# A change to a kernel

A Trainium2 kernel in raw Bass. Each change is traced through the code before it is run; then its result is given, and at the end why.

## The inputs

The reference program's inputs, by name, type and shape:

~~~text
x: float32 [3125, 128]
src: int32 [50000]
dst: int32 [50000]
edge_type_64: int32 [50000]
edge_weight1: float32 [50000, 1]
L0_gnn_W_in: float32 [128, 64]
L0_gnn_b_in: float32 [64]
L0_gnn_W_out: float32 [64, 128]
L0_gnn_b_out: float32 [128]
L1_gnn_weight: float32 [16, 128, 128]
L1_gnn_w_comp: float32 [64, 16]
L1_gnn_h_bias: float32 [128]
L1_gnn_loop_weight: float32 [128, 128]
~~~

## The kernel

This version passes the check below. Parts that the changes do not touch are left out, as marked.

~~~python
from contextlib import ExitStack
import numpy as np
import concourse.bass as bass
from concourse import mybir
F32 = mybir.dt.float32
BF16 = mybir.dt.bfloat16
I32 = mybir.dt.int32
I16 = mybir.dt.int16
U16 = mybir.dt.uint16
ALU = mybir.AluOpType
ACT = mybir.ActivationFunctionType
AX = mybir.AxisListType
ds = bass.ds
P = 128
N = 3125
E = 50000
FEAT = 128
HID = 64
BASES = 16
TYPES = 64
LAYERS = 3
EPS = 1e-5
NG = -(-N // P)
NPAD = NG * P
NT = -(-E // P)
TAIL = E - (NT - 1) * P
TC = -(-NT // P)
WIN = 16
WPG = P // WIN
NW = NG * WPG
HI = P // WIN
LO = NPAD // HI
S = NT + NW - 1
U = 10
TURNS = S // U
HALF = S // 2
RING = 4
FAR = 60000
CCH = 8
CHALF = CCH * P // 2
CBUF = 4
GCH = 16
GRING = 2 * GCH
BATCH = 5
NB = NG // BATCH
PC0 = 11
CT_TURNS = -(-NT // CCH)
H_TURNS = -(-NG // 4)
PART = 3 * HID
AT = 320
SLOT = 256
def tiles_view(flat, c0, c1):
    return flat[c0 * P * P:c1 * P * P].rearrange("(c t e) -> t c e", t=P, e=P)
def build(nc, x, src, dst, etype, norm, W_in, b_in, W_out, b_out, weight, w_comp, h_bias, loop_w, out):
    assert TURNS * U == S
    ctx = ExitStack()
    with ctx:
        def sb(name, shape, dt):
            return ctx.enter_context(nc.sbuf_tensor(name, shape, dt))
        def sem(name):
            return ctx.enter_context(nc.semaphore(name))
        coef_dram = nc.dram_tensor("coef_dram", (P, CT_TURNS * CCH * BASES), F32, kind="Internal").ap()
        h2_dram = nc.dram_tensor("h2_dram", (NPAD, FEAT), F32, kind="Internal").ap()
        CT = sb("CT", [P, NG, NPAD], BF16)
        u0 = sb("u0", [P, NG, PART], BF16)
        ohbuf = sb("ohbuf", [P, U * (P + LO)], BF16)
        acc = sb("acc", [P, NG, HID], F32)
        stage = sb("stage", [P, RING, LO], BF16)
        keyP = sb("keyP", [P, S], F32)
        loP = sb("loP", [P, S], F32)
        dlP = sb("dlP", [P, S], F32)
        src_col = sb("src_col", [P, NT], I32)
        iota16 = sb("iota16", [P, LO], I16)
        ident = sb("ident", [P, P], F32)
# ... lines 75 to 77 left out
        small = sb("small", [P, 8, NG], F32)
# ... lines 79 to 92 left out
        cbuf = cbuf.rearrange("p (b e) -> p b e", b=CBUF)
        ps = ctx.enter_context(nc.psum_tensor("ps", [P, 8, 512], F32))
        psf = ps[:, :, :].rearrange("p b n -> p (b n)")
        late = CT[:, :, :].rearrange("p g n -> p (g n)").bitcast(F32)
        at = [0]
        def carve(n):
            at[0] += n
            assert at[0] <= late.shape[1]
            return late[:, at[0] - n:at[0]]
# ... lines 102 to 127 left out
        x_sb = carve(NG * FEAT).rearrange("p (g f) -> p g f", g=NG)
        hT = carve(2 * 4 * P).rearrange("p (b n) -> p b n", b=2)
        stats = carve(NG * 6).rearrange("p (g k) -> p g k", g=NG)
        mv = carve(NG * 2).rearrange("p (g k) -> p g k", g=NG)
# ... lines 132 to 134 left out
        after = CT[:, :, :].rearrange("p g n -> p (g n)").bitcast(F32)
        at2 = [0]
        def carve2(n):
            at2[0] += n
            assert at2[0] <= after.shape[1]
            return after[:, at2[0] - n:at2[0]]
        coef = carve2(NT * BASES).rearrange("p (t b) -> p t b", b=BASES)
        wrel = carve2(BASES * FEAT).rearrange("p (b o) -> p b o", b=BASES)
        loopw = carve2(FEAT)
        hb = carve2(1)
        wout = carve2(FEAT)[0:HID]
        bout = carve2(FEAT)
        x2 = carve2(NG * FEAT).rearrange("p (g f) -> p g f", g=NG)
        xb = carve2(NG * FEAT).rearrange("p (g f) -> p g f", g=NG)
        h2 = carve2(NG * FEAT).rearrange("p (g f) -> p g f", g=NG)
        relu_out = carve2(NPAD)
        fT = carve2(BATCH * P)[0:HID]
        h2T = carve2(NPAD)
        stats2 = carve2(NG * 6).rearrange("p (g k) -> p g k", g=NG)
        mv2 = carve2(NG * 2).rearrange("p (g k) -> p g k", g=NG)
        gring = carve2(GRING * FEAT).rearrange("p (r f) -> p r f", r=GRING)
        gpair = carve2(U * FEAT).rearrange("p (u f) -> p u f", u=U)
        kpair = carve2(U * WIN * BASES).rearrange("p (u d b) -> p u d b", u=U, b=BASES)
# ... lines 158 to 164 left out
        dve_c = sem("dve_c")
# ... lines 166 to 176 left out
        coef_st = sem("coef_st")
# ... lines 178 to 182 left out
        u_ready = sem("u_ready")
        prop_done = sem("prop_done")
        prop_read = sem("prop_read")
        fin_pe = sem("fin_pe")
        fin_dve = sem("fin_dve")
        fin_act = sem("fin_act")
        fin_pool = sem("fin_pool")
        h2_st = sem("h2_st")
        ld_two = sem("ld_two")
        ld_coef = sem("ld_coef")
        g_in = [sem(f"g_in{i}") for i in range(GRING)]
        gathered = sem("gathered")
        slots2 = sem("slots2")
        pair_in = sem("pair_in")
# ... lines 197 to 204 left out
        def _(sp):
            sp.wait_ge(pool_c, 5)
            full = TC - 1
            rest = NT - 1 - full * P
            for row, flat in ((dst_i, dst), (src_i, src), (norm_f, norm)):
                sp.dma_start(row[:, 0:full, :], tiles_view(flat, 0, full)).then_inc(ld_edge, 16)
                sp.dma_start(row[0:rest, full, :],
                             flat[full * P * P:(NT - 1) * P].rearrange("(t e) -> t e", e=P)).then_inc(ld_edge, 16)
                sp.dma_start(row[rest:rest + 1, full, 0:TAIL],
                             flat[(NT - 1) * P:E].rearrange("(t e) -> t e", t=1)).then_inc(ld_edge, 16)
            sp.dma_start(x_sb[:, 0:NG - 1, :], x[0:(NG - 1) * P].rearrange("(g p) f -> p g f", p=P)).then_inc(ld_x, 16)
            sp.dma_start(x_sb[0:N - (NG - 1) * P, NG - 1, :], x[(NG - 1) * P:N]).then_inc(ld_x, 16)
            sp.dma_start(win_sb[:], W_in).then_inc(ld_par, 16)
            sp.dma_start(bin_sb[:], b_in.unsqueeze(0).broadcast_to([P, HID])).then_inc(ld_par, 16)
            for h in range(2):
                sp.dma_start(wc_sb[h * TYPES:(h + 1) * TYPES, h, :], w_comp).then_inc(ld_par, 16)
            with sp.Fori(0, NG) as g:
                for j in range(WPG):
                    sp.wait_ge(staged, g * WPG + (j + 1))
                    sp.dma_start(CT[WIN * j:WIN * (j + 1), ds(g, 1), :].rearrange("d a (h l) -> d (a h) l", h=HI),
                                 stage[:, j % RING, :]).then_inc(ct_in[j % RING], 16)
            sp.wait_ge(prop_done, LAYERS * NG)
            sp.dma_start(xb[:, 0:NG - 1, :], x[0:(NG - 1) * P].rearrange("(g p) f -> p g f", p=P)).then_inc(ld_two, 16)
            sp.wait_ge(fin_pool, 1)
            sp.dma_start(xb[0:N - (NG - 1) * P, NG - 1, :], x[(NG - 1) * P:N]).then_inc(ld_two, 16)
            sp.dma_start(wout[:], W_out).then_inc(ld_two, 16)
            sp.dma_start(bout[:], b_out.unsqueeze(0).broadcast_to([P, FEAT])).then_inc(ld_two, 16)
            sp.dma_start(loopw[:], loop_w).then_inc(ld_two, 16)
            sp.dma_start(hb[:], h_bias.unsqueeze(1)).then_inc(ld_two, 16)
            sp.dma_start(wrel[:], weight.rearrange("b i o -> i b o")).then_inc(ld_two, 16)
            sp.wait_ge(coef_st, 16 * CT_TURNS)
            sp.dma_start(coef[:], coef_dram[:, 0:NT * BASES]).then_inc(ld_coef, 16)
            for b in range(NB):
                sp.wait_ge(fin_act, 4 * b + 3)
                sp.dma_start(h2_dram[b * BATCH * P:(b + 1) * BATCH * P].rearrange("(g p) f -> p g f", p=P),
                             h2[:, b * BATCH:(b + 1) * BATCH, :]).then_inc(h2_st, 16)
            with sp.Fori(0, NT // GRING) as k:
                for i in range(GRING):
                    sp.wait_ge(g_in[i], (k + 1) * 16)
                    sp.sem_inc(gathered, 1)
            for i in range(NT % GRING):
                sp.wait_ge(g_in[i], 16 * (NT // GRING + 1))
                sp.sem_inc(gathered, 1)
            for b in range(NB):
                sp.wait_ge(ogrp, b + 1)
                lo, hi = b * BATCH, (b + 1) * BATCH
                if b < NB - 1:
                    sp.dma_start(out[lo * P:hi * P].rearrange("(g p) f -> p g f", p=P), h2[:, lo:hi, :]).then_inc(ost, 16)
                else:
                    sp.dma_start(out[lo * P:(hi - 1) * P].rearrange("(g p) f -> p g f", p=P),
                                 h2[:, lo:hi - 1, :]).then_inc(ost, 16)
                    sp.dma_start(out[(hi - 1) * P:N], h2[0:N - (hi - 1) * P, hi - 1, :]).then_inc(ost, 16)
            sp.wait_ge(ost, 16 * (NB + 1))
        @block.gpsimd
        def _(pool):
            pool.memset(dst_i[:, TC - 1, :], FAR).then_inc(pool_c, 1)
            pool.memset(src_i[:, TC - 1, :], 0).then_inc(pool_c, 1)
            pool.memset(norm_f[:, TC - 1, :], 0.0).then_inc(pool_c, 1)
            pool.memset(x_sb[:, NG - 1, :], 0.0).then_inc(pool_c, 1)
            pool.memset(wc_sb[:], 0.0).then_inc(pool_c, 1)
            pool.iota(iota_i[:], pattern=[[1, S]], base=0, channel_multiplier=0).then_inc(pool_c, 1)
# ... lines 266 to 273 left out
            def load_types(turn, b):
                lo = turn * (CCH * P)
                span = slice(lo, lo + CCH * P) if isinstance(turn, int) else ds(lo, CCH * P)
                pool.dma_start(cbuf[:, b, :].bitcast(I32),
                               etype[span].rearrange("(h e) -> h e", h=2).unsqueeze(1)
                               .broadcast_to([2, TYPES, CHALF])).then_inc(et_in[b], 16)
            def type_rows(b, loaded):
                pool.wait_ge(et_in[b], loaded)
                pool.sem_inc(passed, 1)
                pool.tensor_scalar(cbuf[:, b, :], cbuf[:, b, :].bitcast(I32), typ[:, 0:1], None,
                                   ALU.is_equal).then_inc(typed, 1)
            def store_coefs(turn):
                pool.wait_ge(coef_cp, turn + 1)
                at = turn * (CCH * BASES)
                span = slice(at, at + CCH * BASES) if isinstance(turn, int) else ds(at, CCH * BASES)
                pool.dma_start(coef_dram[:, span], coef_out[:]).then_inc(coef_st, 16)
# ... lines 290 to 304 left out
            pool.dma_start(cbuf[0:TYPES, 0, :].bitcast(I32), etype[first_edge:first_edge + CHALF].unsqueeze(0)
                           .broadcast_to([TYPES, CHALF])).then_inc(et_in[0], 16)
            rest = E - first_edge - CHALF
            pool.dma_start(cbuf[TYPES:P, 0, 0:rest].bitcast(I32), etype[first_edge + CHALF:E].unsqueeze(0)
                           .broadcast_to([TYPES, rest])).then_inc(et_in[0], 16)
            type_rows(3, loads)
            store_coefs(last - 3)
            type_rows(0, loads + 32)
            for turn in range(last - 2, last + 1):
                store_coefs(turn)
            pool.wait_ge(prop_done, LAYERS * NG)
            pool.memset(xb[:, NG - 1, :], 0.0).then_inc(fin_pool, 1)
            pool.wait_ge(ld_two, 16 * 7)
            pool.tensor_tensor(xb[:, :, :], xb[:, :, :], bout.unsqueeze(1).broadcast_to([P, NG, FEAT]),
                               ALU.add).then_inc(fin_pool, 1)
            pool.wait_ge(h2_st, 16 * NB)
            def gather(k, half, n, wait):
                if wait:
                    pool.load(reg_t, tab_tile[0:1, ds(k * GCH - GCH, 1)])
                    pool.wait_ge(pair_in, pool.snap(reg_t))
                    pool.sem_inc(passed, 1)
                src_at = ds(k * GCH, n) if not isinstance(k, int) else slice(k * GCH, k * GCH + n)
                pool.tensor_copy(idx_st[:, half, 0:n], src_col[:, src_at]).then_inc(idx_ok, 1)
                pool.wait_ge(idx_ok, k + 1)
                pool.sem_inc(passed, 1)
                for i in range(n):
                    pool.indirect_dma_start(out=gring[:, half * GCH + i, :], out_offset=None, in_=h2_dram,
                                            in_offset=bass.IndirectOffsetOnAxis(ap=idx_st[:, half, i:i + 1], axis=0)
                                            ).then_inc(g_in[half * GCH + i], 16)
            reg_t = pool.alloc_register("tile_pos")
            gather(0, 0, GCH, False)
# ... lines 336 to 341 left out
        def _(dve):
            count = [0]
            def step(ins, wait=True):
                count[0] += 1
                ins.then_inc(dve_c, 1)
                if wait:
                    dve.wait_ge(dve_c, count[0])
# ... lines 349 to 408 left out
                                   None, ALU.mult))
            dve.sem_inc(tables_in, 1)
            dve.wait_ge(ld_x, 32)
            norm_stats(dve, step, x_sb, stats, mv, 0, NG)
            dve.sem_inc(fin_dve, 1)
            dve.wait_ge(act_c, 1)
            norm_scales(dve, step, mv, small, 0, NG)
            dve.sem_inc(fin_dve, 1)
            dve.wait_ge(ld_par, 64)
            for q in range(-(-NG // 4)):
                n = min(4, NG - 4 * q)
                dve.wait_ge(hmul, q + 1)
                dve.tensor_tensor(acc[:, 4 * q:4 * q + n, :],
                                       ps[:, 2 + q % 2, 0:n * HID].rearrange("p (g h) -> p g h", h=HID),
                                       bin_sb[:, :].unsqueeze(1).broadcast_to([P, n, HID]), ALU.add).then_inc(hread, 1)
            dve.wait_ge(hread, H_TURNS)
            dve.sem_inc(setup_over, 1)
            def finish_coefs(c, first=False):
                dve.wait_ge(coef_mm, 1 if first else c + 1)
                if not first:
                    dve.wait_ge(coef_st, c * 16)
                tiles = slice(0, CCH) if first else ds(c * CCH, CCH)
                dve.tensor_tensor(coef_out[:].rearrange("p (t b) -> p t b", b=BASES),
                                  ps[:, 4, 0:CCH * BASES].rearrange("p (t b) -> p t b", b=BASES),
                                  norm_col[:, tiles].unsqueeze(2).broadcast_to([P, CCH, BASES]),
                                  ALU.mult).then_inc(coef_cp, 1)
            def onehots(c, coefs=True):
                first = isinstance(c, int) and c == 0
                for u in range(U):
                    if not first and u % 5 == 0:
                        dve.wait_ge(pairs_done, c * U + (u + 5 - U))
                    s = c * U + u
                    col = slice(s, s + 1) if isinstance(s, int) else ds(s, 1)
                    dve.tensor_scalar(ohA[:, u, :], iota16[:, 0:P], keyP[:, col], None, ALU.is_equal).then_inc(oh_ready, 1)
                    dve.tensor_scalar(ohB[:, u, :], iota16[:], loP[:, col], None, ALU.is_equal).then_inc(oh_ready, 1)
                    if coefs and u == U // 2:
                        finish_coefs(c - 1, isinstance(c, int))
# ... lines 446 to 451 left out
            dve.wait_ge(deg_done, 1)
            deg = ps[:, 7, 0:NG]
            step(dve.tensor_scalar(small[:, 2, :], deg, 1.0, None, ALU.max))
            dve.sem_inc(fin_dve, 1)
            step(dve.tensor_scalar(small[:, 3, :], deg, 0.0, None, ALU.is_gt), False)
            dve.wait_ge(act_c, 2 + NG)
            step(dve.reciprocal(small[:, 4, :], small[:, 4, :]))
            step(dve.tensor_tensor(dis[:], small[:, 4, :], small[:, 3, :], ALU.mult))
            def scaled(k, b):
                return v_tmp[:, k], dis[:, b * BATCH:(b + 1) * BATCH].unsqueeze(2).broadcast_to([P, BATCH, HID])
            def thirds(u, b):
                rows = u[:, b * BATCH:(b + 1) * BATCH, :].rearrange("p g (k h) -> p g k h", k=3)
                v, r = v_tmp[:, 0], v_tmp[:, 1]
                step(dve.tensor_copy(rows[:, :, 0, :], v))
                step(dve.tensor_tensor(r, v, rows[:, :, 0, :], ALU.subtract))
                step(dve.tensor_copy(rows[:, :, 1, :], r))
                step(dve.tensor_tensor(rows[:, :, 2, :], r, rows[:, :, 1, :], ALU.subtract))
                dve.sem_inc(u_ready, 1)
            for b in range(NB):
                v, dis_b = scaled(0, b)
                step(dve.tensor_tensor(v, acc[:, b * BATCH:(b + 1) * BATCH, :], dis_b, ALU.mult))
                thirds(u0, b)
            for layer in range(LAYERS):
                for b in range(NB):
                    got = layer * NB + b
                    dve.wait_ge(prop_done, (got + 1) * BATCH)
                    sums = psf[:, (got % 2) * 1536:(got % 2) * 1536 + BATCH * SLOT].rearrange(
                        "p (g k) -> p g k", k=SLOT)
# ... lines 480 to 488 left out
                    if layer < LAYERS - 1:
                        step(dve.tensor_tensor(v, v, dis_b, ALU.mult))
                        thirds(u1 if layer % 2 == 0 else u0, b)
            dve.wait_ge(dve_c, count[0])
            dve.sem_inc(fin_dve, 1)
            dve.wait_ge(fin_pool, 2)
            for b in range(NB):
                gs = slice(b * BATCH, (b + 1) * BATCH)
                dve.wait_ge(fin_pe, 3 * b + 2)
                step(dve.tensor_tensor(x2[:, gs, :], psf[:, 1024:1024 + BATCH * P].rearrange("p (g f) -> p g f", f=P),
                                       xb[:, gs, :], ALU.add))
                norm_stats(dve, step, x2, stats2, mv2, b * BATCH, (b + 1) * BATCH)
                dve.sem_inc(fin_dve, 1)
                dve.wait_ge(fin_act, 4 * b + 2)
                norm_scales(dve, step, mv2, small, b * BATCH, (b + 1) * BATCH)
                dve.sem_inc(fin_dve, 1)
            dve.wait_ge(ld_coef, 16)
            regs = [dve.alloc_register(f"pair{i}") for i in range(3 * U)]
            iota_w = iota16[:, 0:WIN].unsqueeze(2).broadcast_to([P, WIN, BASES])
            def operands(c, first=False):
                dve.load(regs, tab_dve[0:1, slice(c, c + 1) if isinstance(c, int) else ds(c, 1), :, :]
                         .rearrange("p c k u -> p (c k u)"))
                for u in range(U):
                    if not first and u % 5 == 0:
                        dve.wait_ge(pairs2, c * U + (u + 5 - U))
                    s = c * U + u
                    tile1 = dve.snap(regs[u], min_val=1, max_val=NT)
                    tile = dve.snap(regs[U + u], min_val=0, max_val=NT - 1)
                    slot = dve.snap(regs[2 * U + u], min_val=0, max_val=GRING - 1)
                    dve.wait_ge(gathered, tile1)
                    dve.tensor_copy(gpair[:, u:u + 1, :], gring[:, ds(slot, 1), :]).then_inc(pair_in, 1)
                    col = slice(s, s + 1) if isinstance(s, int) else ds(s, 1)
                    dve.scalar_tensor_tensor(kpair[:, u, :, :], iota_w, dlP[:, col],
                                             coef[:, ds(tile, 1), :].broadcast_to([P, WIN, BASES]),
                                             ALU.is_equal, ALU.mult).then_inc(pair_in, 1)
            operands(0, first=True)
            with dve.Fori(1, TURNS) as c:
                operands(c)
            for b in range(NB):
                gs = slice(b * BATCH, (b + 1) * BATCH)
                dve.wait_ge(tail, b + 1)
                at = (b % 2) * 1024
                dve.tensor_tensor(h2[:, gs, :], x2[:, gs, :],
                                  psf[:, at:at + BATCH * P].rearrange("p (g f) -> p g f", f=P), ALU.add).then_inc(ogrp, 1)
        @block.tensor
        def _(pe):
# ... lines 535 to 580 left out
            def slots(c):
                pe.load(regs, tab_pe[0:1, slice(c, c + 1) if isinstance(c, int) else ds(c, 1), :, :]
                        .rearrange("p c k u -> p (c k u)"))
            def count_pairs(c, b=None, first=False):
                slots(c)
                for u in range(U):
# ... lines 587 to 591 left out
                    pe.matmul(ps[:, ds(slot, 1), 0:LO], ohA[:, u, :], ohB[:, u, :], start=False, stop=True,
                              skip_group_check=True).then_inc(pairs_done, 1)
                    if b is not None and u == U // 2:
                        if not first:
# ... lines 596 to 612 left out
                    last = pe.matmul(ps[:, 7, m:m + 1], CT[:, k, m * P:(m + 1) * P], ones_bf[:, 0:1],
                                     start=(k == 0), stop=(k == NG - 1))
            last.then_inc(deg_done, 1)
            for layer in range(LAYERS):
                u = u0 if layer % 2 == 0 else u1
                pe.wait_ge(u_ready, (layer + 1) * NB)
                for b in range(NB):
                    got = layer * NB + b
                    if got >= 2:
                        pe.wait_ge(prop_read, got - 1)
                    for i in range(BATCH):
                        m = b * BATCH + i
                        at = (got % 2) * 1536 + i * SLOT
                        for k in range(NG):
                            last = pe.matmul(psf[:, at:at + PART], CT[:, k, m * P:(m + 1) * P], u[:, k, :],
                                             start=(k == 0), stop=(k == NG - 1))
                        last.then_inc(prop_done, 1)
            pe.wait_ge(fin_dve, 4)
            pe.wait_ge(ld_two, 16 * 7)
            for b in range(NB):
                for i in range(BATCH):
                    last = pe.transpose(psf[0:HID, i * P:(i + 1) * P], acc[:, b * BATCH + i, :], ident[:])
                last.then_inc(fin_pe, 1)
                pe.wait_ge(fin_act, 4 * b + 1)
                if b:
                    pe.wait_ge(fin_dve, 3 + 2 * b)
                for i in range(BATCH):
                    last = pe.matmul(psf[:, 1024 + i * P:1024 + (i + 1) * P], fT[:, i * P:(i + 1) * P], wout[:],
                                     start=True, stop=True)
                last.then_inc(fin_pe, 1)
                pe.wait_ge(fin_act, 4 * b + 3)
                for i in range(BATCH):
                    last = pe.transpose(psf[:, 2048 + i * P:2048 + (i + 1) * P], h2[:, b * BATCH + i, :], ident[:])
                last.then_inc(fin_pe, 1)
            pe.wait_ge(fin_dve, 4 + 2 * NB)
            pe.wait_ge(fin_act, 4 * NB)
            for r in range(RING):
                pe.matmul(ps[:, r, :], zb, zw, start=True, stop=True).then_inc(slots2, 1)
            greg = [pe.alloc_register(f"grp{i}") for i in range(2)]
            def group_output(g):
                half = g % 2
                pe.wait_ge(zcopied, g * WPG + WPG)
                pe.wait_ge(routed, g + 1)
                bank = ps[:, ds(half + RING, 1), 0:P].rearrange("p a n -> p (a n)")
                for b in range(BASES):
                    rows = zsb[:, ds(half, 1), :, b].rearrange("p a d -> p (a d)")
                    pe.matmul(bank, wrel[:, b, :], rows, start=(b == 0), stop=False)
                pe.matmul(bank, loopw[:], h2T[:, ds(g * P, P)], start=False, stop=True).then_inc(zgrp, 1)
            def sum_pairs(c):
                slots(c)
                for u in range(U):
                    s = c * U + u
                    window1 = pe.snap(regs[u], min_val=1, max_val=NW + 1)
                    slot = pe.snap(regs[U + u], min_val=0, max_val=RING - 1)
                    pe.wait_ge(pair_in, s * 2 + 2)
                    pe.wait_ge(slots2, window1)
                    pe.matmul(ps[:, ds(slot, 1), 0:WIN * BASES], gpair[:, u, :],
                              kpair[:, u, :, :].rearrange("p d b -> p (d b)"), start=False, stop=True,
                              skip_group_check=True).then_inc(pairs2, 1)
            with pe.Fori(0, TURNS) as c:
                sum_pairs(c)
# ... lines 674 to 688 left out
                last.then_inc(tail, 1)
        @block.scalar
        def _(act):
            act.wait_ge(fin_dve, 1)
            act.activation(small[:, 0, :], mv[:, :, 1], ACT.Sqrt).then_inc(act_c, 1)
            act.wait_ge(fin_dve, 2)
            for g in range(NG):
                act.activation(x_sb[:, g, :], x_sb[:, g, :], ACT.Relu, bias=small[:, 1, g:g + 1],
                               scale=small[:, 0, g:g + 1]).then_inc(act_c, 1)
            for q in range(H_TURNS):
                n = min(4, NG - 4 * q)
                act.wait_ge(htrans, q + 1)
                if q >= 2:
                    act.wait_ge(hmul, q - 1)
                act.copy(hT[:, q % 2, 0:n * P], ps[:, q % 2, 0:n * P]).then_inc(hcopied, 1)
            act.wait_ge(tables_in, 3)
            wreg = [act.alloc_register(f"end{i}") for i in range(WPG)]
            def copy_windows(g, first=False):
                act.load(wreg, tab_end[0:1, slice(0, WPG) if first else ds(g * WPG, WPG)])
                for j in range(WPG):
                    act.wait_ge(pairs_done, act.snap(wreg[j], min_val=1, max_val=S))
                    if not (first and j < RING):
                        act.wait_ge(ct_in[j % RING], g * 32 + (16 if j >= RING else 0))
                    act.copy(stage[:, j % RING, :], ps[:, j % RING, 0:LO]).then_inc(staged, 1)
                    act.wait_ge(staged, g * WPG + (j + 1))
                    act.copy(ps[:, j % RING, 0:LO], zeros[:]).then_inc(slots_free, 1)
            copy_windows(0, first=True)
            with act.Fori(1, NG) as g:
                copy_windows(g)
            act.wait_ge(fin_dve, 3)
            act.activation(small[:, 4, :], small[:, 2, :], ACT.Sqrt).then_inc(act_c, 1)
            for b in range(NB):
                act.wait_ge(fin_pe, 3 * b + 1)
                act.mul(fT[:], psf[0:HID, 0:BATCH * P], 1.0 / (LAYERS + 1)).then_inc(fin_act, 1)
                act.wait_ge(fin_dve, 5 + 2 * b)
                gs = slice(b * BATCH, (b + 1) * BATCH)
                act.activation(small[:, 0, gs], mv2[:, gs, 1], ACT.Sqrt).then_inc(fin_act, 1)
                act.wait_ge(fin_dve, 6 + 2 * b)
                for i in range(BATCH):
                    g = b * BATCH + i
                    last = act.activation(h2[:, g, :], x2[:, g, :], ACT.Relu, bias=small[:, 1, g:g + 1],
                                          scale=small[:, 0, g:g + 1])
                    last.then_inc(act_n, 1)
                act.wait_ge(act_n, (b + 1) * BATCH)
                act.sem_inc(fin_act, 1)
                act.wait_ge(fin_pe, 3 * b + 3)
                act.copy(h2T[:, b * BATCH * P:(b + 1) * BATCH * P], psf[:, 2048:2048 + BATCH * P]).then_inc(fin_act, 1)
            act.sem_inc(routed, 2)
            def copy_sums(g, half, wait=True):
                act.load(wreg, tab_end[0:1, ds(g * WPG, WPG) if wait else slice(g * WPG, (g + 1) * WPG)])
                for j in range(WPG):
                    act.wait_ge(pairs2, act.snap(wreg[j], min_val=1, max_val=S))
                    act.copy(zsb[:, half, j * WIN:(j + 1) * WIN, :].rearrange("p d b -> p (d b)"),
                             ps[:, j % RING, 0:WIN * BASES]).then_inc(zcopied, 1)
                    act.wait_ge(zcopied, g * WPG + (j + 1))
                    act.copy(ps[:, j % RING, 0:WIN * BASES], zeros[:, 0:WIN * BASES]).then_inc(slots2, 1)
            def route(g, half):
                act.wait_ge(zgrp, g + 1)
                at = slice(g * P, (g + 1) * P) if isinstance(g, int) else ds(g * P, P)
                act.activation(relu_out[:, at], ps[:, RING + half, 0:P], ACT.Relu, bias=hb[:, 0:1]).then_inc(routed, 1)
            copy_sums(0, 0, False)
            copy_sums(1, 1, False)
# ... lines 751 to 755 left out
            copy_sums(NG - 1, 0, False)
            route(NG - 2, 1)
            route(NG - 1, 0)
def norm_stats(dve, step, rows, stats, mv, lo, hi):
    for g in range(lo, hi):
        step(dve.bn_stats(stats[:, g, :], rows[:, g, :]), g == hi - 1)
    for g in range(lo, hi):
        step(dve.bn_aggr(mv[:, g, :], stats[:, g, :]), g == hi - 1)
    step(dve.tensor_scalar(mv[:, lo:hi, 1], mv[:, lo:hi, 1], EPS, None, ALU.add))
def norm_scales(dve, step, mv, small, lo, hi):
    step(dve.reciprocal(small[:, 0, lo:hi], small[:, 0, lo:hi]))
    step(dve.scalar_tensor_tensor(small[:, 1, lo:hi], mv[:, lo:hi, 0], -1.0, small[:, 0, lo:hi], ALU.mult, ALU.mult))
_ORDER = ("x", "src", "dst", "edge_type_64", "edge_weight1", "L0_gnn_W_in", "L0_gnn_b_in", "L0_gnn_W_out",
          "L0_gnn_b_out", "L1_gnn_weight", "L1_gnn_w_comp", "L1_gnn_h_bias", "L1_gnn_loop_weight")
def kernel(**inputs):
# ... lines 771 to 774 left out
    for name in _ORDER:
# ... lines 776 to 779 left out
        args.append(nc.dram_tensor(name, a.shape, mybir.dt.from_np(a.dtype), kind="ExternalInput").ap())
    out = nc.dram_tensor("out", (N, FEAT), F32, kind="ExternalOutput").ap()
# ... lines 782 to 784 left out
~~~

## The check

Each version is built for the chip and then run in the instruction-level simulator with its race detector on. The run must end, and the outputs must be finite and agree with the reference within bounds. A version can fail by a data race, a semaphore race, a deadlock, NaN or inf, wrong values, a read of memory that it has not written, or a refusal by the build. The simulator fills memory that was never written with NaN and refuses most reads of bytes that still belong to an earlier tile. The race detector takes semaphore waits and drains, with what follows from them, as order. Queue order serves between TensorE's matmuls and transposes, except in the row-tile case below; on another engine it does not order a compute instruction's write after an earlier compute instruction's read, whatever the distance. It also counts as data races, when nothing orders them, two engines on one PSUM bank and 32-partition quadrant, reads included; two matmuls from different row tiles of one tiling mode into one bank and quadrant; and two Pool instructions in which different Q7 cores both read or both write the same 16 partitions, the cores being counted from each operand's start partition. A wait on an engine's compute instruction covers its earlier compute instructions. Most reads of SBUF or PSUM bytes last written under another tensor's name are refused, padding included.

## Change 1, to the kernel above

~~~diff
--- before.py
+++ after.py
@@ -60,14 +60,15 @@
         def sem(name):
             return ctx.enter_context(nc.semaphore(name))
         coef_dram = nc.dram_tensor("coef_dram", (P, CT_TURNS * CCH * BASES), F32, kind="Internal").ap()
+        x2_dram = nc.dram_tensor("x2_dram", (NPAD, FEAT), F32, kind="Internal").ap()
         h2_dram = nc.dram_tensor("h2_dram", (NPAD, FEAT), F32, kind="Internal").ap()
         CT = sb("CT", [P, NG, NPAD], BF16)
         u0 = sb("u0", [P, NG, PART], BF16)
         ohbuf = sb("ohbuf", [P, U * (P + LO)], BF16)
         acc = sb("acc", [P, NG, HID], F32)
         stage = sb("stage", [P, RING, LO], BF16)
-        keyP = sb("keyP", [P, S], F32)
-        loP = sb("loP", [P, S], F32)
+        keys = sb("keys", [P, 2 * S], F32)
+        keyP, loP = keys[:, 0:S], keys[:, S:2 * S]
         dlP = sb("dlP", [P, S], F32)
         src_col = sb("src_col", [P, NT], I32)
         iota16 = sb("iota16", [P, LO], I16)
@@ -93,6 +94,13 @@
         cbuf = cbuf.rearrange("p (b e) -> p b e", b=CBUF)
         ps = ctx.enter_context(nc.psum_tensor("ps", [P, 8, 512], F32))
         psf = ps[:, :, :].rearrange("p b n -> p (b n)")
+        between = ohbuf[:, 0:4 * 2 * BATCH * P].bitcast(F32).rearrange("p (k g f) -> p k g f", k=4, g=BATCH)
+        x2b, h2b = between[:, 0:2], between[:, 2:4]
+        fT = keys[:, 0:(BATCH + 1) // 2 * P]
+        wout = keys[:, BATCH * P:BATCH * P + FEAT]
+        bout = keys[:, BATCH * P + FEAT:BATCH * P + 2 * FEAT]
+        stats2 = keys[:, BATCH * P + 2 * FEAT:BATCH * P + 2 * FEAT + NG * 6].rearrange("p (g k) -> p g k", g=NG)
+        mv2 = keys[:, BATCH * P + 2 * FEAT + NG * 6:BATCH * P + 2 * FEAT + NG * 8].rearrange("p (g k) -> p g k", g=NG)
         late = CT[:, :, :].rearrange("p g n -> p (g n)").bitcast(F32)
         at = [0]
         def carve(n):
@@ -142,16 +150,10 @@
         wrel = carve2(BASES * FEAT).rearrange("p (b o) -> p b o", b=BASES)
         loopw = carve2(FEAT)
         hb = carve2(1)
-        wout = carve2(FEAT)[0:HID]
-        bout = carve2(FEAT)
         x2 = carve2(NG * FEAT).rearrange("p (g f) -> p g f", g=NG)
-        xb = carve2(NG * FEAT).rearrange("p (g f) -> p g f", g=NG)
         h2 = carve2(NG * FEAT).rearrange("p (g f) -> p g f", g=NG)
         relu_out = carve2(NPAD)
-        fT = carve2(BATCH * P)[0:HID]
         h2T = carve2(NPAD)
-        stats2 = carve2(NG * 6).rearrange("p (g k) -> p g k", g=NG)
-        mv2 = carve2(NG * 2).rearrange("p (g k) -> p g k", g=NG)
         gring = carve2(GRING * FEAT).rearrange("p (r f) -> p r f", r=GRING)
         gpair = carve2(U * FEAT).rearrange("p (u f) -> p u f", u=U)
         kpair = carve2(U * WIN * BASES).rearrange("p (u d b) -> p u d b", u=U, b=BASES)
@@ -183,13 +185,30 @@
         u_ready = sem("u_ready")
         prop_done = sem("prop_done")
         prop_read = sem("prop_read")
-        fin_pe = sem("fin_pe")
-        fin_dve = sem("fin_dve")
-        fin_act = sem("fin_act")
-        fin_pool = sem("fin_pool")
-        h2_st = sem("h2_st")
+        norm_made = sem("norm_made")
+        deg_cut = sem("deg_cut")
+        ld_out = sem("ld_out")
+        x_in = [sem(f"x_in{b}") for b in range(2)]
+        biased = sem("biased")
+        acc_done = sem("acc_done")
+        acc_turned = sem("acc_turned")
+        acc_c = sem("acc_c")
+        acc_copied = sem("acc_copied")
+        out_mm = sem("out_mm")
+        x2_added = sem("x2_added")
+        x2_made = sem("x2_made")
+        std_made = sem("std_made")
+        scales_made = sem("scales_made")
+        h2_made = sem("h2_made")
+        x2_st = [sem(f"x2_st{b}") for b in range(2)]
+        h2_st = [sem(f"h2_st{b}") for b in range(2)]
         ld_two = sem("ld_two")
         ld_coef = sem("ld_coef")
+        ld_coefs = sem("ld_coefs")
+        h2_in = sem("h2_in")
+        x2_in = sem("x2_in")
+        h2_turned = sem("h2_turned")
+        h2_copied = sem("h2_copied")
         g_in = [sem(f"g_in{i}") for i in range(GRING)]
         gathered = sem("gathered")
         slots2 = sem("slots2")
@@ -223,21 +242,45 @@
                     sp.wait_ge(staged, g * WPG + (j + 1))
                     sp.dma_start(CT[WIN * j:WIN * (j + 1), ds(g, 1), :].rearrange("d a (h l) -> d (a h) l", h=HI),
                                  stage[:, j % RING, :]).then_inc(ct_in[j % RING], 16)
-            sp.wait_ge(prop_done, LAYERS * NG)
-            sp.dma_start(xb[:, 0:NG - 1, :], x[0:(NG - 1) * P].rearrange("(g p) f -> p g f", p=P)).then_inc(ld_two, 16)
-            sp.wait_ge(fin_pool, 1)
-            sp.dma_start(xb[0:N - (NG - 1) * P, NG - 1, :], x[(NG - 1) * P:N]).then_inc(ld_two, 16)
-            sp.dma_start(wout[:], W_out).then_inc(ld_two, 16)
-            sp.dma_start(bout[:], b_out.unsqueeze(0).broadcast_to([P, FEAT])).then_inc(ld_two, 16)
-            sp.dma_start(loopw[:], loop_w).then_inc(ld_two, 16)
-            sp.dma_start(hb[:], h_bias.unsqueeze(1)).then_inc(ld_two, 16)
-            sp.dma_start(wrel[:], weight.rearrange("b i o -> i b o")).then_inc(ld_two, 16)
-            sp.wait_ge(coef_st, 16 * CT_TURNS)
-            sp.dma_start(coef[:], coef_dram[:, 0:NT * BASES]).then_inc(ld_coef, 16)
+            sp.wait_ge(prop_done, (LAYERS - 1) * NG)
+            for h in range(2):
+                sp.dma_start(wout[h * HID:(h + 1) * HID], W_out).then_inc(ld_out, 16)
+            sp.dma_start(bout, b_out.unsqueeze(0).broadcast_to([P, FEAT])).then_inc(ld_out, 16)
+            def batch_rows(t, b):
+                return t[b * BATCH * P:(b + 1) * BATCH * P].rearrange("(g p) f -> p g f", p=P)
+            def load_x(b):
+                if b < NB - 1:
+                    sp.dma_start(x2b[:, b % 2], batch_rows(x, b)).then_inc(x_in[b % 2], 16)
+                else:
+                    sp.dma_start(x2b[:, b % 2, 0:BATCH - 1, :],
+                                 x[b * BATCH * P:(NG - 1) * P].rearrange("(g p) f -> p g f", p=P)).then_inc(x_in[b % 2], 16)
+                    sp.dma_start(x2b[0:N - (NG - 1) * P, b % 2, BATCH - 1, :], x[(NG - 1) * P:N]).then_inc(x_in[b % 2], 16)
+            load_x(0)
+            load_x(1)
             for b in range(NB):
-                sp.wait_ge(fin_act, 4 * b + 3)
-                sp.dma_start(h2_dram[b * BATCH * P:(b + 1) * BATCH * P].rearrange("(g p) f -> p g f", p=P),
-                             h2[:, b * BATCH:(b + 1) * BATCH, :]).then_inc(h2_st, 16)
+                if b == NB - 2:
+                    sp.wait_ge(prop_done, LAYERS * NG)
+                    sp.dma_start(wrel[:], weight.rearrange("b i o -> i b o")).then_inc(ld_two, 16)
+                    sp.dma_start(loopw[:], loop_w).then_inc(ld_two, 16)
+                    sp.dma_start(hb[:], h_bias.unsqueeze(1)).then_inc(ld_two, 16)
+                    sp.wait_ge(coef_st, 16 * CT_TURNS)
+                    sp.dma_start(coef[:, 0:U, :].rearrange("p t b -> p (t b)"),
+                                 coef_dram[:, 0:U * BASES]).then_inc(ld_coef, 16)
+                sp.wait_ge(x2_made, b + 1)
+                sp.dma_start(batch_rows(x2_dram, b), x2b[:, b % 2]).then_inc(x2_st[b % 2], 16)
+                sp.wait_ge(h2_made, (b + 1) * BATCH)
+                sp.dma_start(batch_rows(h2_dram, b), h2b[:, b % 2]).then_inc(h2_st[b % 2], 16)
+                if b + 2 < NB:
+                    sp.wait_ge(x2_st[b % 2], 16 * (b // 2 + 1))
+                    load_x(b + 2)
+            sp.dma_start(coef[:, U:NT, :].rearrange("p t b -> p (t b)"),
+                         coef_dram[:, U * BASES:NT * BASES]).then_inc(ld_coefs, 16)
+            for b in range(2):
+                sp.wait_ge(h2_st[b], 16 * ((NB + 1 - b) // 2))
+            sp.dma_start(h2[:], h2_dram.rearrange("(g p) f -> p g f", p=P)).then_inc(h2_in, 16)
+            for b in range(2):
+                sp.wait_ge(x2_st[b], 16 * ((NB + 1 - b) // 2))
+            sp.dma_start(x2[:], x2_dram.rearrange("(g p) f -> p g f", p=P)).then_inc(x2_in, 16)
             with sp.Fori(0, NT // GRING) as k:
                 for i in range(GRING):
                     sp.wait_ge(g_in[i], (k + 1) * 16)
@@ -312,12 +355,13 @@
             type_rows(0, loads + 32)
             for turn in range(last - 2, last + 1):
                 store_coefs(turn)
-            pool.wait_ge(prop_done, LAYERS * NG)
-            pool.memset(xb[:, NG - 1, :], 0.0).then_inc(fin_pool, 1)
-            pool.wait_ge(ld_two, 16 * 7)
-            pool.tensor_tensor(xb[:, :, :], xb[:, :, :], bout.unsqueeze(1).broadcast_to([P, NG, FEAT]),
-                               ALU.add).then_inc(fin_pool, 1)
-            pool.wait_ge(h2_st, 16 * NB)
+            pool.wait_ge(ld_out, 48)
+            for b in range(NB):
+                pool.wait_ge(x_in[b % 2], 16 * (b // 2 + 1) + (16 if b == NB - 1 else 0))
+                pool.tensor_tensor(x2b[:, b % 2], x2b[:, b % 2], bout.unsqueeze(1).broadcast_to([P, BATCH, FEAT]),
+                                   ALU.add).then_inc(biased, 1)
+            for b in range(2):
+                pool.wait_ge(h2_st[b], 16 * ((NB + 1 - b) // 2))
             def gather(k, half, n, wait):
                 if wait:
                     pool.load(reg_t, tab_tile[0:1, ds(k * GCH - GCH, 1)])
@@ -409,11 +453,11 @@
                                    None, ALU.mult))
             dve.sem_inc(tables_in, 1)
             dve.wait_ge(ld_x, 32)
-            norm_stats(dve, step, x_sb, stats, mv, 0, NG)
-            dve.sem_inc(fin_dve, 1)
+            norm_stats(dve, step, x_sb, stats, mv, NG)
+            dve.sem_inc(norm_made, 1)
             dve.wait_ge(act_c, 1)
             norm_scales(dve, step, mv, small, 0, NG)
-            dve.sem_inc(fin_dve, 1)
+            dve.sem_inc(norm_made, 1)
             dve.wait_ge(ld_par, 64)
             for q in range(-(-NG // 4)):
                 n = min(4, NG - 4 * q)
@@ -452,7 +496,7 @@
             dve.wait_ge(deg_done, 1)
             deg = ps[:, 7, 0:NG]
             step(dve.tensor_scalar(small[:, 2, :], deg, 1.0, None, ALU.max))
-            dve.sem_inc(fin_dve, 1)
+            dve.sem_inc(deg_cut, 1)
             step(dve.tensor_scalar(small[:, 3, :], deg, 0.0, None, ALU.is_gt), False)
             dve.wait_ge(act_c, 2 + NG)
             step(dve.reciprocal(small[:, 4, :], small[:, 4, :]))
@@ -471,6 +515,20 @@
                 v, dis_b = scaled(0, b)
                 step(dve.tensor_tensor(v, acc[:, b * BATCH:(b + 1) * BATCH, :], dis_b, ALU.mult))
                 thirds(u0, b)
+            def between_blocks(b):
+                dve.wait_ge(out_mm, b + 1)
+                dve.wait_ge(biased, b + 1)
+                rows = x2b[:, b % 2]
+                step(dve.tensor_tensor(rows[:, 0:4, :], ps[:, 7, :].rearrange("p (g f) -> p g f", f=FEAT),
+                                       rows[:, 0:4, :], ALU.add), False)
+                step(dve.tensor_tensor(rows[:, 4, :], ps[:, 6, 384:512], rows[:, 4, :], ALU.add))
+                dve.sem_inc(x2_added, 1)
+                gs = slice(b * BATCH, (b + 1) * BATCH)
+                norm_stats(dve, step, rows, stats2[:, gs, :], mv2[:, gs, :], BATCH)
+                dve.sem_inc(x2_made, 1)
+                dve.wait_ge(std_made, b + 1)
+                norm_scales(dve, step, mv2, small, b * BATCH, (b + 1) * BATCH)
+                dve.sem_inc(scales_made, 1)
             for layer in range(LAYERS):
                 for b in range(NB):
                     got = layer * NB + b
@@ -489,19 +547,12 @@
                     if layer < LAYERS - 1:
                         step(dve.tensor_tensor(v, v, dis_b, ALU.mult))
                         thirds(u1 if layer % 2 == 0 else u0, b)
-            dve.wait_ge(dve_c, count[0])
-            dve.sem_inc(fin_dve, 1)
-            dve.wait_ge(fin_pool, 2)
-            for b in range(NB):
-                gs = slice(b * BATCH, (b + 1) * BATCH)
-                dve.wait_ge(fin_pe, 3 * b + 2)
-                step(dve.tensor_tensor(x2[:, gs, :], psf[:, 1024:1024 + BATCH * P].rearrange("p (g f) -> p g f", f=P),
-                                       xb[:, gs, :], ALU.add))
-                norm_stats(dve, step, x2, stats2, mv2, b * BATCH, (b + 1) * BATCH)
-                dve.sem_inc(fin_dve, 1)
-                dve.wait_ge(fin_act, 4 * b + 2)
-                norm_scales(dve, step, mv2, small, b * BATCH, (b + 1) * BATCH)
-                dve.sem_inc(fin_dve, 1)
+                    else:
+                        dve.wait_ge(dve_c, count[0])
+                        dve.sem_inc(acc_done, 1)
+                        if b:
+                            between_blocks(b - 1)
+            between_blocks(NB - 1)
             dve.wait_ge(ld_coef, 16)
             regs = [dve.alloc_register(f"pair{i}") for i in range(3 * U)]
             iota_w = iota16[:, 0:WIN].unsqueeze(2).broadcast_to([P, WIN, BASES])
@@ -522,8 +573,10 @@
                                              coef[:, ds(tile, 1), :].broadcast_to([P, WIN, BASES]),
                                              ALU.is_equal, ALU.mult).then_inc(pair_in, 1)
             operands(0, first=True)
+            dve.wait_ge(ld_coefs, 16)
             with dve.Fori(1, TURNS) as c:
                 operands(c)
+            dve.wait_ge(x2_in, 16)
             for b in range(NB):
                 gs = slice(b * BATCH, (b + 1) * BATCH)
                 dve.wait_ge(tail, b + 1)
@@ -613,41 +666,68 @@
                     last = pe.matmul(ps[:, 7, m:m + 1], CT[:, k, m * P:(m + 1) * P], ones_bf[:, 0:1],
                                      start=(k == 0), stop=(k == NG - 1))
             last.then_inc(deg_done, 1)
+            def turn_acc(b):
+                pe.wait_ge(acc_done, b + 1)
+                if b:
+                    pe.wait_ge(x2_added, b)
+                for i in range(0, BATCH, 2):
+                    n = min(2, BATCH - i)
+                    rows = acc[:, b * BATCH + i:b * BATCH + i + n, :].rearrange("p g h -> p (g h)")
+                    last = pe.transpose(ps[0:n * HID, 6, i // 2 * P:(i // 2 + 1) * P], rows, ident[:])
+                last.then_inc(acc_turned, 1)
+            def times_w_out(b):
+                pe.wait_ge(acc_copied, b + 1)
+                for i in range(BATCH):
+                    at = 7 * 512 + i * P if i < 4 else 7 * 512 - P
+                    half = slice(i % 2 * HID, (i % 2 + 1) * HID)
+                    last = pe.matmul(psf[:, at:at + P], fT[half, i // 2 * P:(i // 2 + 1) * P], wout[half],
+                                     start=True, stop=True)
+                last.then_inc(out_mm, 1)
             for layer in range(LAYERS):
                 u = u0 if layer % 2 == 0 else u1
-                pe.wait_ge(u_ready, (layer + 1) * NB)
                 for b in range(NB):
                     got = layer * NB + b
                     if got >= 2:
                         pe.wait_ge(prop_read, got - 1)
-                    for i in range(BATCH):
+                    def sums(i, lo, hi):
                         m = b * BATCH + i
                         at = (got % 2) * 1536 + i * SLOT
-                        for k in range(NG):
-                            last = pe.matmul(psf[:, at:at + PART], CT[:, k, m * P:(m + 1) * P], u[:, k, :],
-                                             start=(k == 0), stop=(k == NG - 1))
-                        last.then_inc(prop_done, 1)
-            pe.wait_ge(fin_dve, 4)
-            pe.wait_ge(ld_two, 16 * 7)
-            for b in range(NB):
-                for i in range(BATCH):
-                    last = pe.transpose(psf[0:HID, i * P:(i + 1) * P], acc[:, b * BATCH + i, :], ident[:])
-                last.then_inc(fin_pe, 1)
-                pe.wait_ge(fin_act, 4 * b + 1)
-                if b:
-                    pe.wait_ge(fin_dve, 3 + 2 * b)
-                for i in range(BATCH):
-                    last = pe.matmul(psf[:, 1024 + i * P:1024 + (i + 1) * P], fT[:, i * P:(i + 1) * P], wout[:],
-                                     start=True, stop=True)
-                last.then_inc(fin_pe, 1)
-                pe.wait_ge(fin_act, 4 * b + 3)
-                for i in range(BATCH):
-                    last = pe.transpose(psf[:, 2048 + i * P:2048 + (i + 1) * P], h2[:, b * BATCH + i, :], ident[:])
-                last.then_inc(fin_pe, 1)
-            pe.wait_ge(fin_dve, 4 + 2 * NB)
-            pe.wait_ge(fin_act, 4 * NB)
+                        for k in range(lo, hi):
+                            ins = pe.matmul(psf[:, at:at + PART], CT[:, k, m * P:(m + 1) * P], u[:, k, :],
+                                            start=(k == 0), stop=(k == NG - 1))
+                        if hi == NG:
+                            ins.then_inc(prop_done, 1)
+                    if b == 0:
+                        for part in range(NB):
+                            pe.wait_ge(u_ready, layer * NB + part + 1)
+                            for i in range(0, BATCH, 2):
+                                sums(i, part * BATCH, (part + 1) * BATCH)
+                        for i in range(1, BATCH, 2):
+                            sums(i, 0, NG)
+                    else:
+                        for i in range(BATCH):
+                            sums(i, 0, NG)
+                            if layer == LAYERS - 1 and i == 2:
+                                if b == 1:
+                                    pe.wait_ge(ld_out, 48)
+                                turn_acc(b - 1)
+                            if layer == LAYERS - 1 and i == 4:
+                                times_w_out(b - 1)
+            turn_acc(NB - 1)
+            times_w_out(NB - 1)
+            pe.wait_ge(x2_made, NB)
             for r in range(RING):
                 pe.matmul(ps[:, r, :], zb, zw, start=True, stop=True).then_inc(slots2, 1)
+            pe.wait_ge(h2_in, 16)
+            for b in range(NB):
+                if b >= 2:
+                    pe.wait_ge(h2_copied, b - 1)
+                for i in range(BATCH):
+                    at = 2048 + (b % 2) * 1024 + i * P
+                    last = pe.transpose(psf[:, at:at + P], h2[:, b * BATCH + i, :], ident[:])
+                last.then_inc(h2_turned, 1)
+            pe.wait_ge(h2_copied, NB)
+            pe.wait_ge(ld_two, 48)
             greg = [pe.alloc_register(f"grp{i}") for i in range(2)]
             def group_output(g):
                 half = g % 2
@@ -689,9 +769,9 @@
                 last.then_inc(tail, 1)
         @block.scalar
         def _(act):
-            act.wait_ge(fin_dve, 1)
+            act.wait_ge(norm_made, 1)
             act.activation(small[:, 0, :], mv[:, :, 1], ACT.Sqrt).then_inc(act_c, 1)
-            act.wait_ge(fin_dve, 2)
+            act.wait_ge(norm_made, 2)
             for g in range(NG):
                 act.activation(x_sb[:, g, :], x_sb[:, g, :], ACT.Relu, bias=small[:, 1, g:g + 1],
                                scale=small[:, 0, g:g + 1]).then_inc(act_c, 1)
@@ -715,24 +795,36 @@
             copy_windows(0, first=True)
             with act.Fori(1, NG) as g:
                 copy_windows(g)
-            act.wait_ge(fin_dve, 3)
+            act.wait_ge(deg_cut, 1)
             act.activation(small[:, 4, :], small[:, 2, :], ACT.Sqrt).then_inc(act_c, 1)
-            for b in range(NB):
-                act.wait_ge(fin_pe, 3 * b + 1)
-                act.mul(fT[:], psf[0:HID, 0:BATCH * P], 1.0 / (LAYERS + 1)).then_inc(fin_act, 1)
-                act.wait_ge(fin_dve, 5 + 2 * b)
+            def copy_acc(b):
+                act.wait_ge(acc_turned, b + 1)
+                if b:
+                    act.wait_ge(out_mm, b)
+                act.mul(fT[:, 0:2 * P], ps[:, 6, 0:2 * P], 1.0 / (LAYERS + 1)).then_inc(acc_c, 1)
+                act.mul(fT[0:HID, 2 * P:], ps[0:HID, 6, 2 * P:3 * P], 1.0 / (LAYERS + 1)).then_inc(acc_c, 1)
+                act.wait_ge(acc_c, 2 * b + 2)
+                act.sem_inc(acc_copied, 1)
+            def make_h2(b):
+                act.wait_ge(x2_made, b + 1)
                 gs = slice(b * BATCH, (b + 1) * BATCH)
-                act.activation(small[:, 0, gs], mv2[:, gs, 1], ACT.Sqrt).then_inc(fin_act, 1)
-                act.wait_ge(fin_dve, 6 + 2 * b)
+                act.activation(small[:, 0, gs], mv2[:, gs, 1], ACT.Sqrt).then_inc(std_made, 1)
+                act.wait_ge(scales_made, b + 1)
+                if b >= 2:
+                    act.wait_ge(h2_st[b % 2], 16 * (b // 2))
                 for i in range(BATCH):
                     g = b * BATCH + i
-                    last = act.activation(h2[:, g, :], x2[:, g, :], ACT.Relu, bias=small[:, 1, g:g + 1],
-                                          scale=small[:, 0, g:g + 1])
-                    last.then_inc(act_n, 1)
-                act.wait_ge(act_n, (b + 1) * BATCH)
-                act.sem_inc(fin_act, 1)
-                act.wait_ge(fin_pe, 3 * b + 3)
-                act.copy(h2T[:, b * BATCH * P:(b + 1) * BATCH * P], psf[:, 2048:2048 + BATCH * P]).then_inc(fin_act, 1)
+                    act.activation(h2b[:, b % 2, i, :], x2b[:, b % 2, i, :], ACT.Relu, bias=small[:, 1, g:g + 1],
+                                   scale=small[:, 0, g:g + 1]).then_inc(h2_made, 1)
+            for b in range(NB):
+                copy_acc(b)
+                if b:
+                    make_h2(b - 1)
+            make_h2(NB - 1)
+            for b in range(NB):
+                act.wait_ge(h2_turned, b + 1)
+                at = 2048 + (b % 2) * 1024
+                act.copy(h2T[:, b * BATCH * P:(b + 1) * BATCH * P], psf[:, at:at + BATCH * P]).then_inc(h2_copied, 1)
             act.sem_inc(routed, 2)
             def copy_sums(g, half, wait=True):
                 act.load(wreg, tab_end[0:1, ds(g * WPG, WPG) if wait else slice(g * WPG, (g + 1) * WPG)])
@@ -756,12 +848,12 @@
             copy_sums(NG - 1, 0, False)
             route(NG - 2, 1)
             route(NG - 1, 0)
-def norm_stats(dve, step, rows, stats, mv, lo, hi):
-    for g in range(lo, hi):
-        step(dve.bn_stats(stats[:, g, :], rows[:, g, :]), g == hi - 1)
-    for g in range(lo, hi):
-        step(dve.bn_aggr(mv[:, g, :], stats[:, g, :]), g == hi - 1)
-    step(dve.tensor_scalar(mv[:, lo:hi, 1], mv[:, lo:hi, 1], EPS, None, ALU.add))
+def norm_stats(dve, step, rows, stats, mv, n):
+    for g in range(n):
+        step(dve.bn_stats(stats[:, g, :], rows[:, g, :]), g == n - 1)
+    for g in range(n):
+        step(dve.bn_aggr(mv[:, g, :], stats[:, g, :]), g == n - 1)
+    step(dve.tensor_scalar(mv[:, 0:n, 1], mv[:, 0:n, 1], EPS, None, ALU.add))
 def norm_scales(dve, step, mv, small, lo, hi):
     step(dve.reciprocal(small[:, 0, lo:hi], small[:, 0, lo:hi]))
     step(dve.scalar_tensor_tensor(small[:, 1, lo:hi], mv[:, lo:hi, 0], -1.0, small[:, 0, lo:hi], ALU.mult, ALU.mult))
~~~

### Trace

1. Hunks, in order.
- Buffers: adds `x2_dram`. `keys` [P, 1180] replaces `keyP` and `loP` (S = 391 + 200 - 1 = 590).
- `between` lies over `ohbuf`, giving `x2b` and `h2b`. `fT`, `wout`, `bout`, `stats2`, `mv2` move into `keys`. `xb` goes.
- Semaphores: the `fin_*` group is replaced by one semaphore per event; `x_in`, `x2_st`, `h2_st` come in pairs.
- SP: loads `wout` twice (two partition halves) and `bout`, streams x by batch, stores x2 and h2 by batch, reloads both, splits the coef load at tile U.
- Pool: the memset goes; the bias add is per batch.
- DVE: `between_blocks(b)` runs inside layer 2 and reads PSUM banks 7 and 6; adds `ld_coefs` and `x2_in` waits.
- PE: `turn_acc` and `times_w_out` use banks 6 and 7 inside layer 2; batch 0's sums are split by `u_ready`; h2 transposes come later, in banks 4 to 7.
- ACT: `copy_acc`, `make_h2`, later h2T copies. `norm_stats` takes a count.

2. Do the views fit? `ohbuf` has 10 * (128 + 400) = 5280 bf16 columns, and `between` takes 4*2*5*128 = 5120, which is 2560 fp32 = 4*5*128. In `keys`: `fT` 0 to 384, `wout` 640 to 768, `bout` 768 to 896, `stats2` to 1046, `mv2` to 1096, below 1180. The `carve2` list only shrinks. These fit.

3. Are the old contents dead? `keyP` and `loP` are read by DVE in `onehots`. SP writes `wout` after `prop_done` 50, and those matmuls follow `u_ready`, which DVE raises after completed waits. ACT writes `fT` after `acc_turned`, later still. The one-hots in `ohbuf` were consumed before `deg_done`. The placement of `u1` and `v_tmp` is left out; if `u1` is in `ohbuf`, it is read in layer 1 only and the wait for 50 closes it.

4. Batch 0's early start: does it open two groups in one bank? Interleaved i = 0, 2, 4 start at columns 0, 512, 1024, so banks 0, 1, 2 (3, 4, 5 for odd `got`). i = 1 and 3 start after those groups have ended. `hi == NG` holds once per i, so `prop_done` rises five per batch. Layer 0 now starts at `u_ready` 1, but DVE has waited `act_c` 27 by then, which covers ACT's zero copies into banks 0 to 3. Layer 1 part 0 needs `u_ready` 6; DVE supplies it from batches already summed. Closed.

5. Counts of paired semaphores. `x_in[0]`: b = 0 gives 16, b = 2 gives 32, b = 4 gives 64 from two DMAs; the wait is 48 + 16 = 64. `x_in[1]`: 16, 32. Final `h2_st` waits are 48 and 32, for three and two stores. ACT's reuse waits are 16, 16, 32 for b = 2, 3, 4. `load_x(4)` is issued only after `h2_made` 15 and `x2_st[0]` 32, so buffer 0 is free. All match.

6. Rows 53 to 127 of the last block are no longer zeroed. Buffer 0 there holds batch 2's x2, finite and written under `ohbuf`. Those rows reach only padding rows of `h2`, and the last output DMA stores 53 rows. No NaN follows.

7. Deadlock around layer 2? First trip: PE in b = 1 after i = 2 runs `turn_acc(0)`, needing `acc_done` 1, raised by DVE after batch 0. ACT `copy_acc(0)` gives `acc_copied` 1; PE after i = 4 gives `out_mm` 1. DVE `between_blocks(0)` raises `x2_added` 1 and `x2_made` 1, then waits `std_made` 1, which ACT gives after `copy_acc(1)`. That needs `turn_acc(1)` in b = 2, needing `acc_done` 2 and `x2_added` 1, both already raised, and `prop_read` 11 for the sums, also reached. Last trip: `turn_acc(4)` needs `acc_done` 5 and `x2_added` 4; `between_blocks(3)` raises the latter before it waits `std_made` 4. SP's `prop_done` 75 wait comes after `load_x(4)`, so PE is not held by it. No cycle.

8. Banks 6 and 7 between engines. ACT reads bank 6 before `acc_copied`, and PE's i = 4 product at 3456 (bank 6, column 384) comes after that wait. DVE reads banks 7 and 6 after `out_mm`; PE returns to them only after `x2_added`. No collision between engines.

9. Now PE against PE inside `times_w_out`. The lines are `half = slice(i % 2 * HID, (i % 2 + 1) * HID)` and `pe.matmul(psf[:, at:at + P], fT[half, i // 2 * P:(i // 2 + 1) * P], wout[half], ...)`. For b = 0:
- i = 0: operands on partitions 0 to 63, output columns 3584 to 3711, bank 7, partitions 0 to 127.
- i = 1: operands on partitions 64 to 127, output columns 3712 to 3839, bank 7, partitions 0 to 127.
- i = 2: partitions 0 to 63, bank 7.
- i = 3: partitions 64 to 127, bank 7.

The contraction is 64 rows, so these are 64-row tiles. The Trainium skill's TensorE page says the row tile position must match the operands' start partition: 0 for even i, 64 for odd i. All have 128 output partitions, hence one tiling mode, and cover all four quadrants.

10. Does anything separate i = 0 from i = 1? The only wait is `pe.wait_ge(acc_copied, b + 1)` before the loop, and only the last product increments `out_mm`. Disjoint columns do not help: the Trainium skill's PSUM page says two TensorE writes from different row tiles of one mode into one bank and quadrant collide, and software has to synchronize them. Queue order does not serve across row tiles. The removed code used partitions 0 to 63 for every product, one row tile, so it lacked this hazard. The pair stands unordered on every trip.

11. Do other PE writes share the fault? `turn_acc` contracts over all 128 partitions, one row tile. Its next call waits `x2_added`. The i = 4 product in bank 6 has no partner from the other half there. The later h2 transposes also use 128 rows, in banks 4 and 5 or 6 and 7, with `h2_copied` waits.

12. Remaining places. Tiles 0 to 9 suffice for turn 0, since its ten positions cannot reach tile 10; `ld_coefs` precedes turn 1. x2 and h2 reload into CT after `prop_done` 75 in SP order, and after all stores. `turn_acc` pairs land as block i at partition (i % 2)*64, matching `half`, so the arithmetic is right.

13. Weighing: buffers, counts and the cross-engine handshakes close. What remains is certain on every schedule: in `times_w_out(0)` the products i = 0 and i = 1 come from row tiles 0 and 64 and write bank 7 in all quadrants with no wait between them. The forecast is a data race between TensorE writes in bank 7, first met in layer 2, batch 1.

Verdict before the run: it fails with a data race (chance of passing: 6 in 100).

### Result

The version failed with a data race.

~~~text
PsumBankConflict: PSUM bank conflict (core 0): PE WRITE(ps) and the earlier PE WRITE(ps) both use PSUM bank 7, partitions 0-31, and nothing orders them: the earlier instruction is PE instruction #3017 and engine PE is only synchronized with PE instructions through #2966. PSUM collision: two Tensor Engine matmuls from different row tiles (stationary operands at SBUF partitions 0 and 64, tiling mode 64x128) write the same PSUM bank quadrant (partitions 0-127 and 0-127) without ordering. The PE array runs different row tiles of one tiling mode concurrently; on trn2 this is NRT error 1004 (PSUM_COLLISION) at 4 or more fp32 columns per matmul and silently wrong sums at 1-2 columns.
Prior Instruction I-5760 :  PE Matmult wait:S[acc_copied]>=1 out=[dt.float32@ps_set+3584:[[4096, 128], [1, 128]]] in=[dt.float32@keys_set+640:[[1180, 64], [1, 128]], dt.float32@keys_set:[[1180, 64], [1, 128]]] start_tensor_calc=True stop_tensor_calc=True tile_size=(64, 128) tile_position=(0, 0) 
Current Instruction I-5761 :  PE Matmult out=[dt.float32@ps_set+3712:[[4096, 128], [1, 128]]] in=[dt.float32@keys_set+76160:[[1180, 64], [1, 128]], dt.float32@keys_set+75520:[[1180, 64], [1, 128]]] start_tensor_calc=True stop_tensor_calc=True tile_size=(64, 128) tile_position=(64, 0) 
~~~

## Trying a fix

Steps 9 and 10 found this fault. The prior instruction I-5760 is product i = 0, output 3584, row tile 0; I-5761 is i = 1, output 3712, row tile 64. Both use bank 7. A repair must give the two row tiles separate banks or a completed wait between them.

~~~diff
--- before.py
+++ after.py
@@ -520,7 +520,9 @@
                 dve.wait_ge(biased, b + 1)
                 rows = x2b[:, b % 2]
-                step(dve.tensor_tensor(rows[:, 0:4, :], ps[:, 7, :].rearrange("p (g f) -> p g f", f=FEAT),
-                                       rows[:, 0:4, :], ALU.add), False)
-                step(dve.tensor_tensor(rows[:, 4, :], ps[:, 6, 384:512], rows[:, 4, :], ALU.add))
+                pairs = rows[:, 0:4, :].rearrange("p (g k) f -> p g k f", k=2)
+                for k in range(2):
+                    step(dve.tensor_tensor(pairs[:, :, k, :], ps[:, 7 - k, 0:2 * P].rearrange("p (g f) -> p g f", f=FEAT),
+                                           pairs[:, :, k, :], ALU.add), False)
+                step(dve.tensor_tensor(rows[:, 4, :], ps[:, 7, 2 * P:3 * P], rows[:, 4, :], ALU.add))
                 dve.sem_inc(x2_added, 1)
                 gs = slice(b * BATCH, (b + 1) * BATCH)
@@ -679,5 +681,5 @@
                 pe.wait_ge(acc_copied, b + 1)
                 for i in range(BATCH):
-                    at = 7 * 512 + i * P if i < 4 else 7 * 512 - P
+                    at = (7 - i % 2) * 512 + i // 2 * P
                     half = slice(i % 2 * HID, (i % 2 + 1) * HID)
                     last = pe.matmul(psf[:, at:at + P], fT[half, i // 2 * P:(i // 2 + 1) * P], wout[half],
~~~

Products 0, 2 and 4 now share row tile 0 and bank 7; products 1 and 3 share row tile 64 and bank 6. Bank 6's transposes are already read when `acc_copied` passes, and `x2_added` still holds the next ones back. DVE adds the same five blocks in three instructions, the last wait covering all. The four-dimensional view and an ordering fault hidden by the early stop are the remaining risks; both look small. Chance of passing: 87 in 100.

The patched version passed the check.

The run confirms that no unordered pair is left in the simulator; the patched version was not run on a chip. The patch cures the fault: each bank gets the products of one row tile, and PE gains no wait. DVE now needs three additions for a batch instead of two. The cause's "A repair must give the two row tiles separate banks or a completed wait" is too narrow, since products from one row tile would also do.

## Why change 1 failed

The rule comes from the PSUM page of the Trainium skill and from the check: different row tiles of one tiling mode may not write one bank and quadrant at the same time, and software must order them. Before the change, `fT` and `wout` both lay on the first `HID` partitions, so queue order served for all five products.

A chip would meet this fault too: these matmuls have 128 fp32 columns, and the page reports error 1004 measured at 4 or more.

The trace in hindsight. Steps 9 and 10 decided it, and step 13 rightly places the first meeting in layer 2, batch 1. Step 3 rests partly on the unseen placement of `u1` and `v_tmp`, and step 12's claim about tiles 0 to 9 on position tables that are left out. The patched version keeps the batch counts, semaphore handshakes and early start of steps 4 to 8 and passed the check, which settles those doubts for the simulator only.

To carry over. When a change packs small contractions into different partition ranges, list for each matmul its operands' start partition and its output bank and quadrants. Two different row tiles of one tiling mode writing one bank and quadrant need a wait or an explicit drain between them, even on disjoint columns.
